# A change to a kernel

A Trainium2 kernel in raw Bass. Each change is traced through the code before it is run; then its result is given, and at the end why.

## The inputs

From the reference program:

~~~python
kernel_name = 'mk_macaron_d2_jaxref_r8_9049d6'
~~~

The reference program's inputs, by name, type and shape:

~~~text
L0_attn_x: float32 [2, 512, 256]
L0_attn_Wq: float32 [128, 256]
L0_attn_Wk: float32 [128, 256]
L0_attn_Wv: float32 [256, 256]
L0_attn_Wo: float32 [256, 256]
L0_ffn_lut: float32 [16]
L0_ffn_gate_idx: int32 [688, 256]
L0_ffn_up_idx: int32 [688, 256]
L0_ffn_down_idx: int32 [256, 688]
L1_attn_in_proj_w: float32 [1344, 256]
L1_attn_conv_w: float32 [768, 4]
L1_attn_conv_b: float32 [768]
L1_attn_dt_bias: float32 [64]
L1_attn_A_log: float32 [64]
L1_attn_D: float32 [64]
L1_attn_norm_weight: float32 [512]
L1_attn_out_proj_w: float32 [256, 512]
L1_ffn_SU_ug: float32 [256]
L1_ffn_SU_dp: float32 [1024]
L1_ffn_Wscale_ug: float32 [2048]
L1_ffn_Wscale_dp: float32 [256]
L1_ffn_W_up: float32 [1024, 256]
L1_ffn_W_gate: float32 [1024, 256]
L1_ffn_W_down: float32 [256, 1024]
~~~

## The kernel

This version passes the check below. Parts that the changes do not touch are left out, as marked.

~~~python
import concourse.bass as bass
from concourse import mybir
from contextlib import ExitStack
import numpy as np
B = 2
S = 512
D = 256
P = 128
T = S // P
KD = D // P
INTER0 = 688
M0 = -(-INTER0 // P)
LAST0 = INTER0 - (M0 - 1) * P
LUT = 16
INTER1 = 1024
M1 = INTER1 // P
HEADS = 128
TOPK = 32
# ... lines 19 to 24 stand in the diff
HP = DI // NH
CONVC = 768
CT = CONVC // P
DCONV = 4
LEVELS = 7
NCUM = LEVELS + 3
# ... lines 31 to 37 stand in the diff
    out, rest = [], list(second)
    for i, step in enumerate(first):
        out.append(step)
        if rest and (i + 1) % every == 0:
            out += rest.pop(0)
    return out + sum(rest, [])
def schedule():
    def norm(p):
        return [("stats", p), ("xhat", p), ("front", p)]
    def units(p, m0=0, m1=None):
        return [("unit", p, m) for m in range(m0, TILES_OF[PHASES[p][0]] if m1 is None else m1)]
    def end(p):
        return [("tail", p), ("resid", p)]
    pool_lookups = [("lookpool", i, q) for i in range(DOWN_DVE, M0 // 2) for q in range(4)]
    out = norm(0) + [("look", 0)] + norm(1) + pool_lookups + [("butterfly",), ("look", 1), ("foldug", 0)]
    for m in range(M0):
        out += units(0, m, m + 1)
        out += [("look", m + 2)] if m + 2 < M0 else [("lookdown", m + 2 - M0)]
        out += [("foldug", m + 1)] + (units(1, m, m + 1) if m < 4 else [])
    out += [("foldug", 7)]
# ... lines 58 to 88 stand in the diff
    for m in range(1, M1):
        out += ([("wsplit", m + 4)] if m + 4 < M1 else []) + units(6, m, m + 1)
        out += [("front", 7)] if m == 4 else []
    out += units(7, 0, 1) + end(6) + [("stats", 8), ("xhat", 8)] + units(7, 1, 3) + [("front", 8)]
    def scan_front(b, fill):
        return [("dt", b)] + [("conv", b, c) for c in range(3)] + fill[0] + [("ratio", b)] \
# ... lines 95 to 106 left out
    def single(steps):
        return [[step] for step in steps]
    out += scan_front(0, [[], units(7, 3, 4), units(7, 4, 5)])
    out += weave(scan_levels(0), single(units(7, 5)) + [end(7), [("stats", 9), ("xhat", 9)], [("front", 9)]], 8)
    out += scan_end(0)
    out += scan_front(1, [end(8) + [("stats", 10), ("xhat", 10)], [("front", 10)] + units(10, 0, 1), units(10, 1, 2)])
    out += weave(scan_levels(1), single(units(10, 2)), 6)
    out += scan_end(1) + end(9) + [("stats", 11), ("xhat", 11)] + end(10) + [("front", 11)] + units(11) + end(11)
    return out
def in_parts(p):
    return p >= 4 and PHASES[p][0] in TILES_OF
# ... lines 118 to 123 stand in the diff
    while had.shape[0] < P:
        had = np.block([[had, had], [had, -had]]).astype(np.float32)
    t = np.arange(P)
    cum = np.zeros((NCUM, P, P), np.float32)
    pair = np.zeros((LEVELS, P, P), np.float32)
    r, c = np.meshgrid(t, t, indexing="ij")
    for lv in range(LEVELS):
        half = 1 << lv
        mid = (c // (2 * half)) * 2 * half + half
        right = c >= mid
        cum[lv] = np.where(right, (r >= mid) & (r <= c), (r > c) & (r < mid))
        pair[lv] = (r // (2 * half) == c // (2 * half)) & right & (r < mid)
# ... lines 136 to 158 stand in the diff
        count[bank] += 1
        uses[name] = (bank, count[bank])
    def scan(*name):
        use(4 + ring[0] % 4, *name)
        ring[0] += 1
    for kind, *at in SCHEDULE:
        if kind == "front":
            for k in range(KD):
                use(6 + k, "xT", at[0], k)
        elif kind == "foldug":
            use(at[0] % 4, kind, *at)
        elif kind == "folddn":
            use(4 + at[0] % 2, kind, *at)
        elif kind == "unit":
            slot = 6 if at[0] == 4 else 2 * (UNITS.index(tuple(at)) % 2)
            use(slot, "gate", *at)
            use(slot + 1, "up", *at)
        elif kind == "tail":
            for j in range(2):
                use(4 + j, "tail", at[0], j)
        elif kind == "proj":
            for i, n in enumerate(PROJ):
                use(i % 4, n, at[0])
        elif kind == "qt":
            use(4, "qt", at[0])
# ... lines 184 to 195 stand in the diff
            for k in range(2):
                use(6 + k, "oT", at[0], k)
        elif kind == "G":
            scan("G", at[0])
            scan("BT", at[0])
# ... lines 201 to 207 stand in the diff
    f32, f32r, bf16 = mybir.dt.float32, mybir.dt.float32r, mybir.dt.bfloat16
    i32, u32 = mybir.dt.int32, mybir.dt.uint32
    ALU, ACT = mybir.AluOpType, mybir.ActivationFunctionType
    AX = mybir.AxisListType
    USES = psum_uses()
    ctx = ExitStack()
    with ctx:
        def sb(name, shape, dt=f32):
            return ctx.enter_context(nc.sbuf_tensor(name, shape, dt))
# ... lines 217 to 219 left out
                with nc.sbuf_tensor(name, shape, dt) as handle:
                    handles.append(handle)
            return handles + [sb(*tensors[-1])]
        def sem(name):
            return ctx.enter_context(nc.semaphore(name))
        bank = [ctx.enter_context(nc.psum_tensor(f"bank{i}", [P, 512], f32)) for i in range(8)]
# ... lines 226 to 232 stand in the diff
        XT, XTH = zip(*[overlaid((f"XT{b}", [P, KD, S], f32), (f"XTH{b}", [P, KD, S], f32r)) for b in range(B)])
        STAT = sb("STAT", [P, T, 6])
        MV = sb("MV", [P, T, 2])
        VEPS = sb("VEPS", [P, T])
        RSTD = sb("RSTD", [P, T])
        NHALF = sb("NHALF", [P, T])
        WUGL, WGUH, WGHOST = overlaid(("WUGL", [P, M1, KD, 2, P], f32r), ("WGUH", [P, 2 * KD * INTER0], f32r),
                                      ("WGHOST", [P, 2 * KD * INTER0 + M0 * D], f32))
# ... lines 241 to 244 left out
        HT = [sb(f"HT{b}", [P, M1, S]) for b in range(B)]
        SG = [sb(f"SG{i}", [P, S]) for i in range(2)]
        WSUG = sb("WSUG", [P, 2 * M1])
        WSUG16 = sb("WSUG16", [P, 2 * M1])
        SUUG = sb("SUUG", [P, KD])
        SUDP = sb("SUDP", [P, M1])
# ... lines 251 to 253 left out
        CW = sb("CW", [P, CT, DCONV])
# ... lines 255 to 259 left out
        XTLB, LOWS, U = overlaid(("XTL", [P, B, KD, S], f32r), ("LOWS", [P, B * KD * S + 2 * KD * INTER0], f32r), ("U", [P, USIZE], f32))
        XTL = [XTLB[:, b] for b in range(B)]
        WGUL = LOWS[:, B * KD * S:]
        cur = [0]
        def part(n):
            cur[0] += n
            assert cur[0] <= USIZE, cur[0]
            return U[:, cur[0] - n:cur[0]]
        def ht(b, at, n):
            return HT[b][:, :, :].rearrange("p a b -> p (a b)")[:, at:at + n]
        NIDX = 2 * KD * INTER0 + M0 * D
# ... lines 271 to 275 left out
        MASK = [part(CHUNK) for _ in range(4)]
        SEL = [part(CHUNK) for _ in range(7)]
        TERM = [part(CHUNK) for _ in range(2)]
        WUGRAW = [part(2 * INTER1) for _ in range(KD)]
        WDNRAW = [part(4 * D) for _ in range(2)]
        BUTTER = [part(4 * D) for _ in range(2)]
# ... lines 282 to 285 left out
        V = [[[part(S) for _ in range(2)] for _ in range(SETS)] for _ in range(B)]
        cur_v = B * KD * S + 2 * KD * INTER0
        HIGHG = [U[:, cur_v + i * CHUNK:cur_v + (i + 1) * CHUNK] for i in range(2)]
        assert cur_v + 2 * CHUNK <= cur[0]
        QS = [[part(S) for _ in range(SETS)] for _ in range(B)]
        KEYS = [[part(S) for _ in range(SETS)] for _ in range(B)]
        QM = [part(S) for _ in range(B)]
        TOP = part(TOPK)
        IDX8 = part(TOPK)
        IA, IB = part(TOPK), part(TOPK)
        IAF, IBF = part(TOPK), part(TOPK)
        EXPO = [part(TOPK) for _ in range(2)]
        IAT, IBT = part(TOPK), part(TOPK)
        VB = ht(0, 0, 2 * S)
        OHC = ht(0, 2 * S, G32 * 32 // 2).bitcast(bf16)
        OHA = ht(0, 4 * S, G32 * 16)
        OHB = part(G32 * 4 * 32 // 2).bitcast(bf16)
# ... lines 303 to 311 stand in the diff
        OT = part(2 * S)
        OTMP = part(D // SETS)
        cur[0] = B * KD * S
        WIN = part(KD * 1344).rearrange("p (k n) -> p k n", k=KD)
        XC = part(CT * S).rearrange("p (c s) -> p c s", c=CT)
        ZS = part(T * DI).rearrange("p (t n) -> p t n", t=T)
        XTOK = part(T * DI).rearrange("p (t n) -> p t n", t=T)
        XDT = [ht(b, 4 * S, T * DI).rearrange("p (t n) -> p t n", t=T) for b in range(B)]
# ... lines 320 to 325 left out
        W = [part(DI) for _ in range(3)]
        Y = part(DI)
        RF = [part(DI) for _ in range(2)]
        DTU, DTR = RF[0][:, 0:T * NH], RF[0][:, T * NH:2 * T * NH]
        DTP, DTQ = RF[1][:, 0:T * NH], RF[1][:, T * NH:2 * T * NH]
        ST = [part(DI) for _ in range(2)]
# ... lines 332 to 342 left out
        tables_in = sem("tables_in")
# ... lines 344 to 373 left out
        oh_zero = sem("oh_zero")
        onehot_ready = sem("onehot_ready")
        vb_ready = sem("vb_ready")
        v_rest_ready = sem("v_rest_ready")
        v3_ready = sem("v3_ready")
# ... lines 379 to 385 stand in the diff
        dtabs_ready = sem("dtabs_ready")
        dtexp_ready = sem("dtexp_ready")
        ratio_ready = sem("ratio_ready")
        da_ready = sem("da_ready")
        xdt_ready = sem("xdt_ready")
# ... lines 391 to 395 left out
        def full(eng, *name):
            i, n = USES[name]
            eng.wait_ge(bank_full[i], n)
            return bank[i]
        def emptied(*name):
            return bank_free[USES[name][0]]
        def copied(eng, *name):
            i, n = USES[name]
            eng.wait_ge(bank_free[i], n)
        SPLIT = [s[1] for s in SCHEDULE if s[0] == "front" and in_parts(s[1])]
        def ghost_tile(m):
            return slice(m * CHUNK, m * CHUNK + 2 * KD * (LAST0 if m == M0 - 1 else P))
        def weights_of(w, m):
            return w[:, :, :].rearrange("p k (h n) -> p k h n", h=2)[:, :, :, m * P:(m + 1) * P]
        def looked_up(eng):
            eng.wait_ge(ghost_w, M0 + DOWN_DVE)
            eng.wait_ge(ghost_w_pool, M0 // 2 - DOWN_DVE)
        @block.sync
        def _(sp):
            sp.dma_start(X[:, 0:T, :], x[0:S, :].rearrange("(t p) d -> p t d", p=P)).then_inc(x_in[0], 16)
# ... lines 416 to 418 left out
            sp.dma_start(X[:, T:2 * T, :], x[S:2 * S, :].rearrange("(t p) d -> p t d", p=P)).then_inc(x_in[1], 16)
# ... lines 420 to 422 left out
            sp.dma_start(dn[:, 0:(M0 - 1) * D].rearrange("p (m n) -> p m n", n=D),
                         down_idx[0:(M0 - 1) * P, :].rearrange("(m p) n -> p m n", p=P)).then_inc(down_idx_in, 16)
            sp.dma_start(dn[0:LAST0, (M0 - 1) * D:M0 * D], down_idx[(M0 - 1) * P:INTER0, :]).then_inc(down_idx_in, 16)
            looked_up(sp)
            sp.dma_start(WQKV, w_qkv).then_inc(attn_w_in, 16)
# ... lines 428 to 444 left out
        def _(pool):
            pool.memset(IDX[:, 2 * KD * INTER0 + (M0 - 1) * D:NIDX], 0.0).then_inc(idx_zero, 1)
            steps = [0]
            def link(ins):
                steps[0] += 1
                ins.then_inc(pool_step, 1)
                pool.wait_ge(pool_step, steps[0])
# ... lines 452 to 466 left out
            def butterfly():
# ... lines 468 to 480 left out
                nc.gpsimd.tensor_scalar(WSUG16[:, :], WSUG[:, :], 1.0 / 16.0, None, ALU.mult).then_inc(small_ready, 1)
# ... lines 482 to 484 left out
            def clear():
# ... lines 486 to 488 left out
                for i in range(2):
                    nc.gpsimd.memset(VM[i], 0.0).then_inc(oh_zero, 1)
# ... lines 491 to 502 left out
            def time_steps(b):
# ... lines 504 to 514 left out
                link(nc.gpsimd.tensor_tensor(DTA.rearrange("p (t h) -> p t h", t=T), v3,
                                             NEGA[:, :].unsqueeze(1).to_broadcast([P, T, NH]), ALU.mult))
                nc.gpsimd.tensor_scalar(DTA, DTA, -1.0, None, ALU.mult).then_inc(da_ready, 1)
            def weighted(b, t, lv):
                if (t, lv) == (0, 0):
                    for i in range(NCUM // 2):
                        copied(pool, "cum", b, i)
# ... lines 522 to 525 left out
                if n >= 3:
                    full(pool, *wname(n - 3))
                xd = XDT[b][:, t, :].rearrange("p (h c) -> p h c", c=HP)
                ft = F.rearrange("p (i t h) -> p i t h", i=NCUM, t=T)[:, tab, t, :]
                nc.gpsimd.tensor_tensor(W[n % 3].rearrange("p (h c) -> p h c", c=HP), xd,
                                        ft.unsqueeze(2).to_broadcast([P, NH, HP]), ALU.mult).then_inc(w_ready, 1)
            for kind, *at in SCHEDULE:
                if kind == "stats":
# ... lines 534 to 539 left out
                elif kind == "folddn":
                    i = at[0]
                    copied(pool, "folddn", i)
                    nc.gpsimd.tensor_tensor(WDN[:, 2 * i:2 * i + 2, :], WDN[:, 2 * i:2 * i + 2, :],
                                            WSDP.unsqueeze(1).to_broadcast([P, 2, D]),
                                            ALU.mult).then_inc(fold_scaled, 1)
                elif kind == "clear":
                    clear()
                elif kind == "turn":
# ... lines 549 to 564 stand in the diff
                    weighted(*at)
                elif kind == "st":
                    weighted(at[0], at[1], LEVELS)
                elif kind == "rr":
                    pool.wait_ge(ss_ready, T * (at[0] + 1))
                    link(nc.gpsimd.tensor_scalar(SSM, SS, 1.0 / DI, EPS, ALU.mult, ALU.add))
                    nc.gpsimd.tensor_tensor(RR, SSM, NHALF[:, :], ALU.pow).then_inc(rr_ready, 1)
        @block.scalar
        def _(act):
            steps = [0]
            def link(ins):
                steps[0] += 1
                ins.then_inc(act_step, 1)
                act.wait_ge(act_step, steps[0])
            act.dma_start(CST[:, 0:C_CUM], cst[:, 0:C_CUM]).then_inc(cst_in, 16)
# ... lines 580 to 595 left out
            act.dma_start(CST[:, C_CUM:C_ALL], cst[:, C_CUM:C_ALL]).then_inc(tables_in, 16)
            def take_xT(p):
                kind, b = PHASES[p]
                for k in range(KD):
                    src = full(act, "xT", p, k)
                    if in_parts(p):
                        nc.scalar.activation(XTH[b][:, k, :], src[:, :], ACT.Copy).then_inc(xT_high, 1)
                    else:
                        nc.scalar.activation(XT[b][:, k, :], src[:, :], ACT.Copy).then_inc(emptied("xT", p, k), 1)
            def high_ghost(m):
                if m == 0:
                    act.wait_ge(vb_ready, 2 * (B * SETS - 1) + 1)
                at = ghost_tile(m)
                high = HIGHG[m % 2][:, 0:at.stop - at.start].bitcast(f32r)
                nc.scalar.activation(high, WGU[:, at], ACT.Copy).then_inc(g_high, 1)
                act.wait_ge(g_low, m + 1)
                nc.scalar.activation(WGUH[:, at], high, ACT.Copy).then_inc(g_split, 1)
            def high_weights(m):
                if m == 0:
                    full(act, "up", 5, M0 - 1)
                nc.scalar.activation(HIGH[m % 2].bitcast(f32r), weights_of(WUG, m), ACT.Copy).then_inc(w_high, 1)
                act.wait_ge(w_low, m + 1)
# ... lines 618 to 635 stand in the diff
                rows = LAST0 if (kind == "F0" and m == M0 - 1) else P
                if u >= 2:
                    copied(act, "up", *UNITS[u - 2])
                src = full(act, "gate", p, m)
                if kind == "F0":
                    ins = nc.scalar.activation(SG[u % 2][0:rows, :], src[0:rows, :], ACT.Silu)
                else:
                    if m == 0:
                        act.wait_ge(small_ready, 1)
# ... lines 645 to 667 stand in the diff
            for kind, *at in SCHEDULE:
                if kind == "front":
                    take_xT(*at)
                elif kind == "foldug":
                    c, n = at[0] // 4, at[0] % 4
                    if at[0] == 0:
                        act.wait_ge(small_in, 16 * 11)
                    src = full(act, "foldug", *at)
                    nc.scalar.activation(WUG[:, c, n * 512:(n + 1) * 512], src[:, :], ACT.Copy,
                                         scale=SUUG[:, c:c + 1]).then_inc(emptied("foldug", *at), 1)
                elif kind == "folddn":
                    i = at[0]
                    src = full(act, "folddn", i)
                    link(nc.scalar.activation(WDN[:, 2 * i, :], src[:, 0:D], ACT.Copy, scale=SUDP[:, 2 * i:2 * i + 1]))
                    nc.scalar.activation(WDN[:, 2 * i + 1, :], src[:, D:2 * D], ACT.Copy,
                                         scale=SUDP[:, 2 * i + 1:2 * i + 2]).then_inc(emptied("folddn", i), 1)
                elif kind == "clear":
                    act.wait_ge(nega_ready, 16)
                    nc.scalar.activation(NEGA[:, :], NEGA[:, :], ACT.Exp).then_inc(nega_ready, 1)
                elif kind == "gsplit":
                    high_ghost(*at)
                elif kind == "wsplit":
                    high_weights(*at)
                elif kind == "unit":
# ... lines 692 to 699 stand in the diff
                        src = full(act, "oT", at[0], k)
                        nc.scalar.activation(ot[:, k, :], src[:, :], ACT.Copy).then_inc(emptied("oT", at[0], k), 1)
                elif kind == "conv":
                    b, c = at
                    src = full(act, "conv", b, c)
                    nc.scalar.activation(XC[:, c, :], src[:, :], ACT.Identity, bias=CB[:, c:c + 1],
                                         scale=CW[:, c, DCONV - 1:DCONV]).then_inc(conv_ready, 1)
                    if c >= 1:
                        silu_conv(b, c - 1)
                elif kind == "dt":
                    b = at[0]
                    act.wait_ge(dtabs_ready, b + 1)
                    nc.scalar.activation(DTU, DTA, ACT.Exp, scale=-1.0).then_inc(dtexp_ready, 1)
                elif kind == "z":
                    if at[1] == 0:
                        silu_conv(at[0], CT - 1)
                    src = full(act, "z", *at)
                    nc.scalar.activation(ZS[:, at[1], :], src[:, :], ACT.Silu).then_inc(emptied("z", *at), 1)
                elif kind == "G":
                    src = full(act, "BT", *at)
                    nc.scalar.activation(BT, src[:, :], ACT.Copy).then_inc(emptied("BT", *at), 1)
                elif kind == "xt":
                    src = full(act, "xt", *at)
                    nc.scalar.activation(XTOK[:, at[1], :], src[:, :], ACT.Copy).then_inc(emptied("xt", *at), 1)
                elif kind == "cum":
                    b, i = at
                    src = full(act, "cum", b, i)
                    nc.scalar.activation(F[:, i * 2 * T * NH:(i + 1) * 2 * T * NH], src[:, :], ACT.Exp)\
                      .then_inc(emptied("cum", b, i), 1)
# ... lines 729 to 734 left out
                elif kind == "yT":
                    b, t = at
                    src = full(act, "yT", b, t)
                    nc.scalar.activation(YT[b][:, t, :], src[:, :], ACT.Copy).then_inc(emptied("yT", b, t), 1)
        @block.vector
        def _(dve):
            steps = [0]
            def link(ins):
                steps[0] += 1
                ins.then_inc(dve_step, 1)
                dve.wait_ge(dve_step, steps[0])
# ... lines 746 to 768 left out
            def stats(p):
# ... lines 770 to 779 left out
            def xhat(p):
# ... lines 781 to 786 left out
                for t in range(T):
                    nc.vector.tensor_scalar(XH[:, t, :], X[:, b * T + t, :], MV[:, t, 0:1], RSTD[:, t:t + 1],
                                            ALU.subtract, ALU.mult).then_inc(xhat_ready, 1)
            def low_xT(p):
                b = PHASES[p][1]
                for k in range(KD):
                    src = full(dve, "xT", p, k)
                    dve.wait_ge(xT_high, KD * SPLIT.index(p) + k + 1)
                    nc.vector.tensor_tensor(XTL[b][:, k, :], src[:, :], XTH[b][:, k, :].bitcast(f32),
                                            ALU.subtract).then_inc(emptied("xT", p, k), 1)
# ... lines 797 to 808 left out
            def residual(p):
# ... lines 810 to 812 left out
                for j in range(2):
# ... lines 814 to 821 left out
                    else:
                        scale = {"F0": 0.5, "A": 1.0, "F1": 0.5 / 32.0}[kind]
                        xs = X[:, b * T + 2 * j:b * T + 2 * j + 2, :].rearrange("p t d -> p (t d)")
                        ins = nc.vector.scalar_tensor_tensor(xs, src[:, :], scale, xs, ALU.mult, ALU.add)
                    if j == 0:
                        ins.then_inc(emptied("tail", p, 0), 1)
                        dve.wait_ge(emptied("tail", p, 0), USES[("tail", p, 0)][1])
                    else:
                        ins.then_inc(emptied("tail", p, 1), 1)
                        dve.wait_ge(emptied("tail", p, 1), USES[("tail", p, 1)][1])
            iota_b = IOTA.unsqueeze(1).to_broadcast([P, G32, 32])
            iota_a = CST[:, C_IOTA:C_IOTA + 16].unsqueeze(1).to_broadcast([P, G32, 16])
            def pick_keys(n, r):
# ... lines 835 to 837 left out
                keys = KEYS[b][s]
# ... lines 839 to 843 left out
                else:
                    nc.vector.tensor_scalar(EXPO[n % 2], TOP, TOP[:, 0:1], None, ALU.subtract).then_inc(top_ready, 1)
                    dve.wait_ge(top_ready, n + 1)
            def one_hots(n):
                b, s = n // SETS, n % SETS
                idx = IDX8.bitcast(u32)
                if n == 0:
                    dve.wait_ge(tables_in, 16)
# ... lines 852 to 866 left out
                for k in range(4):
                    rows = slice(32 * k, 32 * k + 32)
# ... lines 869 to 885 left out
            def pick_values(n):
# ... lines 887 to 889 left out
                for i in range(2):
# ... lines 891 to 894 left out
                    ins.then_inc(emptied("gat", n, i), 1)
# ... lines 896 to 911 left out
            def combine(n, t):
# ... lines 913 to 927 left out
                nc.vector.tensor_tensor(tm, sums[:, :, :, 3:5], four(RD).unsqueeze(3).to_broadcast(to), ALU.mult)\
                    .then_inc(emptied("ot", n, t), 1)
# ... lines 930 to 932 left out
            def ffn_unit(p, m):
                kind, b = PHASES[p]
                u = UNITS.index((p, m))
                rows = LAST0 if (kind == "F0" and m == M0 - 1) else P
# ... lines 937 to 945 left out
                ins.then_inc(emptied("up", p, m), 1)
            def heads(ap):
# ... lines 948 to 951 left out
            def time_steps(b):
                src = full(dve, "dt", b)
                v3 = DTV.rearrange("p (t h) -> p t h", t=T)
                nc.vector.tensor_tensor(v3, src[:, 0:T * NH].rearrange("p (t h) -> p t h", t=T),
                                        DTB[:, :].unsqueeze(1).to_broadcast([P, T, NH]), ALU.add)\
                    .then_inc(emptied("dt", b), 1)
                copied(dve, "dt", b)
                nc.vector.tensor_scalar(DTA.bitcast(i32), DTV.bitcast(i32), 0x7FFFFFFF, None, ALU.bitwise_and).then_inc(dtabs_ready, 1)
            def mask_products(b):
# ... lines 961 to 969 left out
                ins.then_inc(emptied("G", b), 1)
# ... lines 971 to 978 left out
            def span(name, t, i, tab):
                src = full(dve, *name)
                nc.vector.tensor_tensor(heads(RF[i % 2]), heads(src[:, :]), spread(tab, t), ALU.mult).then_inc(emptied(*name), 1)
# ... lines 982 to 988 left out
            def state(b, t):
                src = full(dve, "st", b, t)
                if t == 0:
                    nc.vector.tensor_copy(ST[0], src[:, :]).then_inc(emptied("st", b, t), 1)
                else:
                    link(nc.vector.tensor_tensor(heads(ST[t % 2]), heads(ST[(t - 1) % 2]), spread(LEVELS + 2, t), ALU.mult))
                    nc.vector.tensor_tensor(ST[t % 2], ST[t % 2], src[:, :], ALU.add).then_inc(emptied("st", b, t), 1)
                copied(dve, "st", b, t)
            for kind, *at in SCHEDULE:
# ... lines 998 to 1022 left out
                elif kind == "qt":
                    src = full(dve, "qt", *at)
                    nc.vector.tensor_scalar(QM[at[0]], src[:, :], 0.0, None, ALU.is_gt).then_inc(emptied("qt", *at), 1)
# ... lines 1026 to 1037 left out
                elif kind == "conv":
# ... lines 1039 to 1047 left out
                    ins.then_inc(emptied("conv", b, c), 1)
                elif kind == "dt":
                    time_steps(*at)
                elif kind == "ratio":
# ... lines 1052 to 1054 left out
                    nc.vector.tensor_tensor(DTR, DTU, DTP, ALU.mult).then_inc(ratio_ready, 1)
                elif kind == "G":
                    mask_products(*at)
                elif kind == "xt":
# ... lines 1059 to 1062 left out
                    nc.vector.tensor_tensor(heads(XDT[b][:, t, :]), heads(XTOK[:, t, :]),
                                            v3[:, t, :].unsqueeze(2).to_broadcast([P, NH, HP]), ALU.mult).then_inc(xdt_ready, 1)
# ... lines 1065 to 1074 left out
                elif kind == "yg":
# ... lines 1076 to 1079 left out
                    nc.vector.tensor_tensor(XTOK[:, t, :], Y, ZS[:, t, :], ALU.mult).then_inc(yg_ready, 1)
                    dve.wait_ge(yg_ready, T * b + t + 1)
        @block.tensor
        def _(pe):
            def begin(*name):
                i, n = USES[name]
                if n > 1:
                    pe.wait_ge(bank_free[i], n - 1)
                return bank[i]
            def done(ins, *name):
                ins.then_inc(bank_full[USES[name][0]], 1)
            def front(p):
# ... lines 1092 to 1114 left out
            def ffn_unit(p, m):
                kind, b = PHASES[p]
                rows = LAST0 if (kind == "F0" and m == M0 - 1) else P
# ... lines 1118 to 1126 left out
                for i, name in enumerate(("gate", "up")):
                    dst = begin(name, p, m)
                    terms = []
                    for k in range(KD):
                        x_high, x_low = XTH[b][:, k, :], XTL[b][:, k, :]
                        if kind == "F0":
                            at = m * CHUNK + (i * KD + k) * rows
                            at = slice(at, at + rows)
                            if p < B:
                                terms += [(WGU[:, at], XT[b][:, k, :])]
                                continue
# ... lines 1138 to 1143 left out
                    for t, (w, xt) in enumerate(terms):
                        ins = nc.tensor.matmul(dst[0:rows, :], w, xt, start=(t == 0), stop=(t == len(terms) - 1))
                    done(ins, name, p, m)
            def gather(n):
                pe.wait_ge(onehot_ready, n + 1)
                pe.wait_ge(v3_ready, n + 1)
                v3 = [v.rearrange("p (c a g) -> p c a g", c=2, a=16) for v in V3]
                for i in range(2):
                    dst = begin("gat", n, i)
                    for g in range(16):
                        gg = 16 * i + g
                        for k in range(3):
# ... lines 1156 to 1182 stand in the diff
                dst = begin("ot", n, t)
                for j in range(4):
                    ins = nc.tensor.transpose(dst[:, j * P:(j + 1) * P], OC[:, j, t * P:(t + 1) * P], IDENT)
                done(ins, "ot", n, t)
            def tail(p):
                kind, b = PHASES[p]
                if kind == "F0":
                    if p == 0:
                        looked_up(pe)
                    for m in range(M0):
                        copied(pe, "up", p, m)
                    rows = [LAST0 if m == M0 - 1 else P for m in range(M0)]
                    terms = [(lambda t, m=m: HT[b][0:rows[m], m, t * P:(t + 1) * P], WDOWN[0:rows[m], m * D:(m + 1) * D]) for m in range(M0)]
                if kind == "F1":
                    pe.wait_ge(fold_scaled, 4)
                    for m in range(M1):
                        copied(pe, "up", p, m)
                    terms = [(lambda t, m=m: HT[b][:, m, t * P:(t + 1) * P], WDN[:, m, :]) for m in range(M1)]
                if kind == "A":
                    copied(pe, "oT", b, 0)
                    copied(pe, "oT", b, 1)
                    terms = [(lambda t, k=k: OT[:, k * S + t * P:k * S + (t + 1) * P], WO[:, k, :]) for k in range(2)]
                if kind == "M":
                    pe.wait_ge(small_ready, 2)
                    for t in range(T):
                        copied(pe, "yT", b, t)
                    terms = [(lambda t, c=c: YT[b][:, t, c * P:(c + 1) * P], WOUT[:, c, :]) for c in range(4)]
                for j in range(2):
                    dst = begin("tail", p, j)
# ... lines 1212 to 1215 left out
                    done(ins, "tail", p, j)
            pe.wait_ge(cst_in, 16)
            for kind, *at in SCHEDULE:
                if kind == "front":
                    front(*at)
                elif kind == "foldug":
# ... lines 1222 to 1225 left out
                    dst = begin("foldug", i)
# ... lines 1227 to 1229 left out
                    done(ins, "foldug", i)
                elif kind == "folddn":
# ... lines 1232 to 1234 left out
                    dst = begin("folddn", i)
                    done(nc.tensor.matmul(dst[:, :], HAD, BUTTER[i // 2][:, (i % 2) * 2 * D:(i % 2 + 1) * 2 * D],
# ... lines 1237 to 1239 left out
                elif kind == "tail":
                    tail(*at)
                elif kind == "proj":
                    for k in range(KD):
                        copied(pe, "xT", B + at[0], k)
                    projections(*at)
                elif kind == "qt":
# ... lines 1247 to 1254 stand in the diff
                    b = at[0]
                    pe.wait_ge(oh_ready, T * SETS * (b + 1))
                    for k in range(2):
                        dst = begin("oT", b, k)
                        for t in range(T):
                            ins = nc.tensor.transpose(dst[:, t * P:(t + 1) * P], OH[:, t * D + k * P:t * D + (k + 1) * P], IDENT)
                        done(ins, "oT", b, k)
                elif kind == "conv":
                    b, c = at
                    dst = begin("conv", b, c)
# ... lines 1265 to 1267 left out
                    done(ins, "conv", b, c)
                elif kind == "dt":
                    b = at[0]
                    for k in range(KD):
                        copied(pe, "xT", 4 * B + b, k)
                    pe.wait_ge(win_in, 16)
                    dst = begin("dt", b)
# ... lines 1275 to 1278 left out
                    done(ins, "dt", b)
                elif kind == "z":
                    b, t = at
                    dst = begin("z", b, t)
# ... lines 1283 to 1285 left out
                    done(ins, "z", b, t)
# ... lines 1287 to 1305 left out
                elif kind == "cum":
                    b, i = at
                    if i == 0:
                        pe.wait_ge(da_ready, b + 1)
                        pe.wait_ge(tables_in, 16)
# ... lines 1311 to 1315 left out
                elif kind == "lev":
# ... lines 1317 to 1321 left out
                    dst = begin("lev", b, t, lv)
                    pe.wait_ge(w_ready, n + 1)
                    col = (t * LEVELS + lv) * P
                    done(nc.tensor.matmul(dst[:, :], GM[:, col:col + P], W[n % 3], start=True, stop=True), "lev", b, t, lv)
                elif kind == "off":
                    b, t = at
                    dst = begin("off", b, t)
                    copied(pe, "st", b, t - 1)
                    done(nc.tensor.matmul(dst[:, :], XC[:, 5, t * P:(t + 1) * P], ST[(t - 1) % 2],
                                          start=True, stop=True), "off", b, t)
                elif kind == "st":
                    b, t = at
                    n = wcount(b, t, LEVELS)
                    dst = begin("st", b, t)
                    pe.wait_ge(w_ready, n + 1)
                    done(nc.tensor.matmul(dst[:, :], BT[:, t * P:(t + 1) * P], W[n % 3], start=True, stop=True), "st", b, t)
                elif kind == "yT":
                    b, t = at
                    pe.wait_ge(yg_ready, T * b + t + 1)
                    dst = begin("yT", b, t)
                    for c in range(4):
                        ins = nc.tensor.transpose(dst[:, c * P:(c + 1) * P], XTOK[:, t, c * P:(c + 1) * P], IDENT)
                    done(ins, "yT", b, t)
def kernel(**inputs):
    import concourse.bacc as _bacc
    from concourse.bass_utils import run_bass_kernel_spmd as _run
    inp = {k: np.asarray(v) for k, v in inputs.items()}
    def rows(w, k):
        return np.ascontiguousarray(w.reshape(k, P, -1).transpose(1, 0, 2))
    def spread(v):
        return np.ascontiguousarray(np.broadcast_to(v, (P, v.shape[0])))
    def dup(w, s):
# ... lines 1354 to 1360 stand in the diff
    gu_idx = np.concatenate([rows(inp[name][m * P:(m + 1) * P].T, KD).reshape(P, -1)
                             for m in range(M0) for name in ("L0_ffn_gate_idx", "L0_ffn_up_idx")], axis=1)
    w_up, w_gate = inp["L1_ffn_W_up"], inp["L1_ffn_W_gate"]
    arrays = {
        "x": inp["L0_attn_x"].reshape(B * S, D),
# ... lines 1366 to 1369 left out
        "w_ug": np.concatenate([w_up, w_gate], axis=0).T.reshape(KD, P, 2 * INTER1),
        "w_dn": inp["L1_ffn_W_down"].T.reshape(2, 4, P, D).transpose(0, 2, 1, 3),
        "su_ug": inp["L1_ffn_SU_ug"].reshape(KD, P).T,
        "su_dp": inp["L1_ffn_SU_dp"].reshape(M1, P).T,
        "ws_ug": inp["L1_ffn_Wscale_ug"].reshape(2 * M1, P).T,
        "ws_dp": spread(inp["L1_ffn_Wscale_dp"]),
        "w_qkv": rows(w_qkv, KD),
        "w_qt": rows(wq[order].T, KD),
        "w_o": rows(w_o, 2),
        "w_in": rows(inp["L1_attn_in_proj_w"].T, KD),
        "conv_w": rows(inp["L1_attn_conv_w"], CT),
        "conv_b": inp["L1_attn_conv_b"].reshape(CT, P).T,
# ... lines 1382 to 1384 left out
        "norm_w": inp["L1_attn_norm_weight"].reshape(4, P).T,
        "w_out": rows(inp["L1_attn_out_proj_w"].T, 4),
# ... lines 1387 to 1389 left out
    for name, a in arrays.items():
        a = np.ascontiguousarray(a)
# ... lines 1392 to 1397 left out
~~~

## The check

Each version is built for the chip and then run in the instruction-level simulator with its race detector on. The run must end, and the outputs must be finite and agree with the reference within bounds. A version can fail by a data race, a semaphore race, a deadlock, NaN or inf, wrong values, a read of memory that it has not written, or a refusal by the build. The simulator fills memory that was never written with NaN and refuses most reads of bytes that still belong to an earlier tile.

## Change 1, to the kernel above

~~~diff
--- before.py
+++ after.py
@@ -19,6 +19,7 @@
 ROUNDS = TOPK // 8
 SETS = 2
 GR = 16
+QUADS = GR // 4
 G32 = 32
 DI = 512
 NH = 64
@@ -31,7 +32,6 @@
 EPS = 1e-5
 LOWEST = -3.0e38
 DOWN_DVE = 2
-LAG = 2
 PHASES = [(kind, b) for kind in ("F0", "A", "F0", "F1", "M", "F1") for b in range(B)]
 TILES_OF = {"F0": M0, "F1": M1}
 def weave(first, second, every):
@@ -58,31 +58,34 @@
     out += end(0) + [("stats", 2), ("xhat", 2), ("folddn", 0)] + units(1, 4, 5) + [("front", 2)]
     out += [("folddn", i) for i in range(1, 4)] + [("clear",), ("proj", 0)]
     out += [("keys", 0, 0), ("turn", 0), ("keys", 0, 1), ("split", 0), ("keys", 0, 2), ("keys", 0, 3)] + units(1, 5)
-    out += [("qt", 0), ("hots", 0)] + end(1) + [("stats", 3), ("xhat", 3), ("gather", 0), ("front", 3)]
+    out += [("qt", 0), ("hots", 0)] + end(1) + [("stats", 3), ("xhat", 3), ("perm", 0), ("gather", 0), ("front", 3)]
     out += [("keys", 1, 0), ("keys", 1, 1), ("values", 0), ("turn", 1), ("keys", 1, 2), ("keys", 1, 3), ("proj", 1), ("split", 1), ("hots", 1), ("qt", 1)]
-    for n in range(2 * SETS):
-        for g in range(GR + LAG):
-            out += [("att", n, g)]
-            if n and 1 <= g <= T:
-                out += [("ot", n - 1, g - 1)]
-            if g == 6 and n + 1 < 2 * SETS:
-                out += [("gather", n + 1)]
-            if n + 2 < 2 * SETS and g in (2, 4, 6, 8):
-                out += [("keys", n + 2, (g - 2) // 2)]
-            if g == 9 and n + 1 < 2 * SETS:
-                out += [("values", n + 1)]
-            if g == 10 and n + 2 < 2 * SETS:
-                out += [("turn", n + 2)]
-            if g == 12 and n + 2 < 2 * SETS:
-                out += [("split", n + 2), ("hots", n + 2)]
-            if n == 2 and g == 10:
-                out += [("oT", 0), ("tail", 2), ("resid", 2), ("stats", 4), ("xhat", 4)]
-            if n == 3 and g < M0:
-                out += [("gsplit", g)]
-            if n == 2 and g == 15:
-                out += [("front", 4)]
-            if n == 3 and g >= 5 and g % 2 == 1 and (g - 5) // 2 < M0:
-                out += units(4, (g - 5) // 2, (g - 5) // 2 + 1)
+    for k in range(2 * SETS * QUADS + 1):
+        n, i = divmod(k, QUADS)
+        if n < 2 * SETS:
+            out += [("arg", n, i)]
+        if k:
+            out += [("pv", (k - 1) // QUADS, (k - 1) % QUADS)]
+        if n == 2 * SETS:
+            break
+        if i == 0 and n + 2 < 2 * SETS:
+            out += [("keys", n + 2, 0), ("keys", n + 2, 1)]
+        if i == 1:
+            out += [("ot", n - 1, t) for t in range(T)] if n else []
+            out += [("perm", n + 1), ("gather", n + 1)] if n + 1 < 2 * SETS else []
+        if i == 2:
+            out += [("keys", n + 2, 2), ("keys", n + 2, 3)] if n + 2 < 2 * SETS else []
+            out += [("values", n + 1)] if n + 1 < 2 * SETS else []
+        if i == 3 and n + 2 < 2 * SETS:
+            out += [("turn", n + 2), ("split", n + 2), ("hots", n + 2)]
+        if n == 2 and i == 1:
+            out += [("oT", 0), ("tail", 2), ("resid", 2), ("stats", 4), ("xhat", 4)]
+        if n == 2 and i == 2:
+            out += [("gsplit", m) for m in range(3)]
+        if n == 2 and i == 3:
+            out += [("front", 4)] + [("gsplit", m) for m in range(3, M0)]
+        if n == 3:
+            out += units(4, (0, 2, 4, 5)[i], (2, 4, 5, 6)[i])
     out += [("ot", 3, t) for t in range(T)] + [("oT", 1), ("tail", 3), ("resid", 3), ("tail", 4), ("stats", 5), ("xhat", 5)]
     out += [("resid", 4), ("front", 5), ("stats", 6), ("xhat", 6)] + units(5, 0, 2) + [("front", 6)] + units(5, 2)
     out += [("wsplit", m) for m in range(5)] + [("tail", 5), ("resid", 5), ("stats", 7)] + units(6, 0, 1) + [("xhat", 7)]
@@ -118,6 +121,10 @@
 SCHEDULE = schedule()
 NORMS = [s[1] for s in SCHEDULE if s[0] == "stats"]
 UNITS = [s[1:] for s in SCHEDULE if s[0] == "unit"]
+def quad_heads():
+    p = np.arange(P)
+    quad, i, m = p // 32, p // 4 % 4, p % 4
+    return 32 * (m // 2) + 2 * (4 * i + quad) + m % 2
 def constants():
     ident = np.eye(P, dtype=np.float32)
     had = np.array([[1.0]], np.float32)
@@ -136,23 +143,27 @@
     cum[LEVELS] = r <= c
     cum[LEVELS + 1] = r > c
     cum[LEVELS + 2] = 1.0
-    rows = t
-    q, g = (rows // 32) % 2, rows % 32
-    slot = np.zeros((P, GR, 4), np.float32)
-    slot[rows, g // 2, 2 * q + g % 2] = 1.0
+    quad, sign, i, m = t // 32, t // 16 % 2, t // 4 % 4, t % 4
+    slot = np.zeros((P, QUADS, 4), np.float32)
+    slot[t, i, m] = 1.0
+    perm = np.zeros((P, P), np.float32)
+    perm[64 * sign + quad_heads(), t] = 1.0
+    side = (1.0 - 2.0 * sign).astype(np.float32)[:, None]
     iota32 = np.broadcast_to(np.arange(32, dtype=np.float32), (P, 32))
     return np.concatenate([
         ident, had, -had,
         cum.transpose(1, 0, 2).reshape(P, -1),
         pair.transpose(1, 0, 2).reshape(P, -1),
-        slot.reshape(P, -1), iota32,
+        slot.reshape(P, -1), iota32, perm, side,
     ], axis=1).astype(np.float32)
 C_ID, C_H, C_NH = 0, P, 2 * P
 C_CUM = 3 * P
 C_PAIR = C_CUM + NCUM * P
 C_SLOT = C_PAIR + LEVELS * P
-C_IOTA = C_SLOT + GR * 4
-C_ALL = C_IOTA + 32
+C_IOTA = C_SLOT + QUADS * 4
+C_PERM = C_IOTA + 32
+C_SIDE = C_PERM + P
+C_ALL = C_SIDE + 1
 def psum_uses():
     uses, count, ring = {}, [0] * 8, [0]
     def use(bank, *name):
@@ -184,12 +195,13 @@
         elif kind == "gather":
             for i in range(2):
                 use(6 + i, "gat", at[0], i)
-        elif kind == "att":
-            n, g = at
-            if g < GR:
-                use(4 + g % 2, "arg", n, g)
-            if g % 4 == 2 and g < GR:
-                use(g // 4, "O", n, g // 4)
+        elif kind == "perm":
+            use(6, kind, *at)
+        elif kind == "arg":
+            for quad in range(4):
+                use(quad, "arg", *at, quad)
+        elif kind == "pv":
+            use(4 + at[1] % 2, "O", *at)
         elif kind == "ot":
             use(6 + at[1] % 2, kind, *at)
         elif kind == "oT":
@@ -201,7 +213,6 @@
         elif kind in ("conv", "dt", "z", "xt", "cum", "lev", "off", "st", "yT"):
             scan(kind, *at)
     return uses
-COPY_AT = {6: 0, 10: 1, 14: 2, 17: 3}
 PROJ = ("k0", "v00", "v01", "k1", "v10", "v11", "q0", "q1")
 def program(nc, x, cst, gu_idx, down_idx, lut, w_ug, w_dn, su_ug, su_dp, ws_ug, ws_dp,
             w_qkv, w_qt, w_o, w_in, conv_w, conv_b, dt_bias, a_log, skip_d, norm_w, w_out, out):
@@ -226,7 +237,9 @@
         CST = sb("CST", [P, C_ALL])
         IDENT = CST[:, C_ID:C_ID + P]
         HAD, NHAD = CST[:, C_H:C_H + P], CST[:, C_NH:C_NH + P]
-        SLOT = CST[:, C_SLOT:C_SLOT + GR * 4]
+        SLOT = CST[:, C_SLOT:C_SLOT + QUADS * 4]
+        PERM = CST[:, C_PERM:C_PERM + P]
+        SIDE = CST[:, C_SIDE:C_SIDE + 1]
         IOTA = CST[:, C_IOTA:C_IOTA + 32]
         X = sb("X", [P, B * T, D])
         XH = sb("XH", [P, T, D])
@@ -303,9 +316,10 @@
         V3 = [part(S).bitcast(bf16) for _ in range(3)]
         PR = ht(0, 5 * S, G32 * 2 * 16)
         VS = part(G32 * 2)
-        AW = [part(GR * P) for _ in range(2)]
+        AW = [part(QUADS * P) for _ in range(2)]
+        EXPOP = [part(TOPK) for _ in range(2)]
         VM = [part(GR * 32) for _ in range(2)]
-        E = [ht(1, (5 + i) * S, S) for i in range(3)]
+        E = [ht(1, (4 + i) * S, S) if i < 4 else part(S) for i in range(8)]
         OC = ht(1, 0, 4 * S).rearrange("p (j s) -> p j s", j=4)
         OH = part(T * D)
         RD, R1 = part(P // SETS), part(P // SETS)
@@ -379,7 +393,6 @@
         top_ready = sem("top_ready")
         aw_ready = sem("aw_ready")
         vm_ready = sem("vm_ready")
-        e_used = sem("e_used")
         oh_ready = sem("oh_ready")
         conv_ready = sem("conv_ready")
         xc_ready = sem("xc_ready")
@@ -549,16 +562,16 @@
                     split_values(at[0], 1)
                 elif kind == "split":
                     split_values(at[0], 2)
-                elif kind == "hots":
+                elif kind == "perm":
                     n = at[0]
-                    pool.wait_ge(top_ready, n + 1)
+                    copied(pool, "perm", n)
                     if n == 0:
                         pool.wait_ge(tables_in, 16)
                     if n >= 2:
                         full(pool, "O", n - 2, 3)
                     aw = AW[n % 2].rearrange("p (g j) -> p g j", j=32)
-                    nc.gpsimd.tensor_tensor(aw, EXPO[n % 2].unsqueeze(1).to_broadcast([P, GR * 4, 32]),
-                                            SLOT.unsqueeze(2).to_broadcast([P, GR * 4, 32]), ALU.mult).then_inc(aw_ready, 1)
+                    nc.gpsimd.tensor_tensor(aw, EXPOP[n % 2].unsqueeze(1).to_broadcast([P, QUADS * 4, 32]),
+                                            SLOT.unsqueeze(2).to_broadcast([P, QUADS * 4, 32]), ALU.mult).then_inc(aw_ready, 1)
                 elif kind == "ratio":
                     time_steps(*at)
                 elif kind == "lev":
@@ -618,18 +631,20 @@
                 nc.scalar.activation(weights_of(WUGH, m), HIGH[m % 2].bitcast(f32r), ACT.Copy).then_inc(w_split, 1)
             def take_projections(b):
                 lo, hi = slice(0, 64), slice(64, P)
+                if b == 0:
+                    act.wait_ge(tables_in, 16)
                 for name in PROJ:
                     src = full(act, name, b)
                     s = int(name[1])
+                    if name[0] == "q":
+                        nc.scalar.activation(QS[b][s], src[:, :], ACT.Relu, scale=SIDE).then_inc(emptied(name, b), 1)
+                        continue
                     if name[0] == "k":
-                        dst, func, scale = KEYS[b][s], ACT.Copy, -1.0
-                    elif name[0] == "v":
-                        dst, func, scale = V[b][s][int(name[2])], ACT.Copy, 1.0
+                        dst, scale = KEYS[b][s], -1.0
                     else:
-                        dst, func, scale = QS[b][s], ACT.Relu, -1.0
-                    top = dst[lo, :] if name[0] == "q" else dst[lo, ::-1]
-                    link(nc.scalar.activation(top, src[lo, :], func))
-                    nc.scalar.activation(dst[hi, :], src[hi, :], func, scale=scale).then_inc(emptied(name, b), 1)
+                        dst, scale = V[b][s][int(name[2])], 1.0
+                    link(nc.scalar.activation(dst[lo, ::-1], src[lo, :], ACT.Copy))
+                    nc.scalar.activation(dst[hi, :], src[hi, :], ACT.Copy, scale=scale).then_inc(emptied(name, b), 1)
             def silu_gate(p, m):
                 kind = PHASES[p][0]
                 u = UNITS.index((p, m))
@@ -645,23 +660,18 @@
                     ins = nc.scalar.activation(SG[u % 2][:, :], src[:, :], ACT.Silu,
                                                scale=WSUG16[:, M1 + m:M1 + m + 1])
                 ins.then_inc(emptied("gate", p, m), 1)
-            def attend(n, g):
-                if g < GR:
-                    k = n * GR + g
-                    if k >= 3:
-                        n3, g3 = divmod(k - 3, GR)
-                        if g3 % 4 == 3:
-                            full(act, "O", n3, g3 // 4)
-                        else:
-                            act.wait_ge(e_used, k - 2 - (k - 2) // 4)
-                    src = full(act, "arg", n, g)
-                    nc.scalar.activation(E[k % 3], src[:, :], ACT.Exp).then_inc(emptied("arg", n, g), 1)
-                j = COPY_AT.get(g)
-                if j is not None:
-                    if n and j == 0:
-                        full(act, "ot", n - 1, T - 1)
-                    src = full(act, "O", n, j)
-                    nc.scalar.activation(OC[:, j, :], src[:, :], ACT.Copy).then_inc(emptied("O", n, j), 1)
+            def exponentials(n, i):
+                k = n * QUADS + i
+                if k >= 2:
+                    full(act, "O", (k - 2) // QUADS, (k - 2) % QUADS)
+                for quad in range(4):
+                    src = full(act, "arg", n, i, quad)
+                    nc.scalar.activation(E[4 * (k % 2) + quad], src[:, :], ACT.Exp).then_inc(emptied("arg", n, i, quad), 1)
+            def take_sums(n, i):
+                if n and i == 0:
+                    full(act, "ot", n - 1, T - 1)
+                src = full(act, "O", n, i)
+                nc.scalar.activation(OC[:, i, :], src[:, :], ACT.Copy).then_inc(emptied("O", n, i), 1)
             def silu_conv(b, c):
                 copied(act, "conv", b, c)
                 nc.scalar.activation(XC[:, c, :], XC[:, c, :], ACT.Silu).then_inc(xc_ready, 1)
@@ -692,8 +702,16 @@
                     silu_gate(*at)
                 elif kind == "proj":
                     take_projections(*at)
-                elif kind == "att":
-                    attend(*at)
+                elif kind == "perm":
+                    n = at[0]
+                    if n >= 2:
+                        act.wait_ge(aw_ready, n - 1)
+                    src = full(act, "perm", n)
+                    nc.scalar.activation(EXPOP[n % 2], src[:, 0:TOPK], ACT.Copy).then_inc(emptied("perm", n), 1)
+                elif kind == "arg":
+                    exponentials(*at)
+                elif kind == "pv":
+                    take_sums(*at)
                 elif kind == "oT":
                     ot = OT.rearrange("p (k n) -> p k n", k=2)
                     for k in range(2):
@@ -1156,27 +1174,33 @@
                             ins = nc.tensor.matmul(dst[:, g * 32:(g + 1) * 32], OHB[:, gg * P:(gg + 1) * P],
                                                    v3[k][:, :, :, gg], start=(k == 0), stop=(k == 2))
                     done(ins, "gat", n, i)
-            def attend(n, step):
+            def reorder(n):
+                pe.wait_ge(top_ready, n + 1)
+                if n == 0:
+                    pe.wait_ge(tables_in, 16)
+                dst = begin("perm", n)
+                done(nc.tensor.matmul(dst[:, 0:TOPK], PERM, EXPO[n % 2], start=True, stop=True), "perm", n)
+            def scores(n, i):
                 b, s = n // SETS, n % SETS
-                if step == 0:
+                if i == 0:
                     pe.wait_ge(aw_ready, n + 1)
+                    copied(pe, f"q{s}", b)
+                for quad in range(4):
+                    dst = begin("arg", n, i, quad)
+                    heads = slice(32 * quad, 32 * quad + 32)
+                    done(nc.tensor.matmul(dst[:, :], AW[n % 2][heads, i * P:(i + 1) * P], QS[b][s][heads, :],
+                                          start=True, stop=True), "arg", n, i, quad)
+            def weigh(n, i):
+                if i == 0:
                     pe.wait_ge(vm_ready, n + 1)
-                    copied(pe, f"q{s}", b)
-                if step < GR:
-                    dst = begin("arg", n, step)
-                    done(nc.tensor.matmul(dst[:, :], AW[n % 2][:, step * P:(step + 1) * P], QS[b][s],
-                                          start=True, stop=True), "arg", n, step)
-                if step >= LAG:
-                    g = step - LAG
-                    copied(pe, "arg", n, g)
-                    dst = begin("O", n, g // 4) if g % 4 == 0 else bank[USES[("O", n, g // 4)][0]]
-                    at = 32 * (g % 4)
-                    ins = nc.tensor.matmul(dst[at:at + 32, :], VM[n % 2][:, g * 32:(g + 1) * 32], E[(n * GR + g) % 3],
-                                           start=True, stop=True)
-                    if g % 4 == 3:
-                        done(ins, "O", n, g // 4)
-                    else:
-                        ins.then_inc(e_used, 1)
+                for quad in range(4):
+                    copied(pe, "arg", n, i, quad)
+                dst = begin("O", n, i)
+                for quad in range(4):
+                    g = 4 * i + quad
+                    ins = nc.tensor.matmul(dst[32 * quad:32 * quad + 32, :], VM[n % 2][:, g * 32:(g + 1) * 32],
+                                           E[4 * ((n * QUADS + i) % 2) + quad], start=True, stop=True)
+                done(ins, "O", n, i)
             def turn_sums(n, t):
                 if t == 0:
                     copied(pe, "O", n, 3)
@@ -1247,8 +1271,12 @@
                     queries(*at)
                 elif kind == "gather":
                     gather(*at)
-                elif kind == "att":
-                    attend(*at)
+                elif kind == "perm":
+                    reorder(*at)
+                elif kind == "arg":
+                    scores(*at)
+                elif kind == "pv":
+                    weigh(*at)
                 elif kind == "ot":
                     turn_sums(*at)
                 elif kind == "oT":
@@ -1354,7 +1382,7 @@
         return np.concatenate([w[64 * s:64 * s + 64]] * 2, axis=0).T
     wq, wk, wv = inp["L0_attn_Wq"], inp["L0_attn_Wk"], inp["L0_attn_Wv"]
     wvh = wv.reshape(HEADS, 2, D)
-    w_qkv = np.concatenate([dup(wq, 0), dup(wq, 1), dup(wk, 0), dup(wk, 1)]
+    w_qkv = np.concatenate([wq[64 * s + quad_heads()].T for s in range(SETS)] + [dup(wk, 0), dup(wk, 1)]
                            + [dup(wvh[:, c], s) for s in range(SETS) for c in range(2)], axis=1)
     order = np.array([64 * s + 32 * q + 2 * g + e for s in range(SETS) for g in range(GR) for q in range(2) for e in range(2)])
     w_o = inp["L0_attn_Wo"].T.reshape(HEADS, 2, D)[order].reshape(D, D)
~~~

### Trace

1. Hunks in order.
 - `QUADS = 4` added; `LAG`, `COPY_AT` and the semaphore `e_used` removed.
 - `schedule()`: 18-step `att` loop replaced by 17 trips of `arg`/`pv`; `perm` added; `keys`, `ot`, `gather`, `values`, `turn`, `oT`, `tail`, `resid`, `gsplit`, `front 4` and units of phase 4 moved.
 - `quad_heads`, constants `slot`, `perm`, `side`; `C_PERM`, `C_SIDE`, `C_ALL`.
 - `psum_uses`: `perm` on bank 6, `arg` on banks 0-3, `O` on 4 and 5.
 - Views `SLOT`, `PERM`, `SIDE`; buffers `AW` smaller, `EXPOP` new, `E` three to eight.
 - Pool: `hots` branch becomes `perm`. ACT: projections, `exponentials`, `take_sums`, `perm`. PE: `reorder`, `scores`, `weigh`. Host: query columns of `w_qkv`.

2. Constants. The widths are 3·128 + 10·128 + 7·128 + 16 + 32 + 128 + 1, which equals `C_ALL`. The columns from `C_CUM` on arrive under `tables_in`. PE waits for that at `reorder(0)`, and ACT waits at `take_projections(0)` before `scale=SIDE`. Each new reader is covered.

3. Do the permuted heads still match? Row t has quad t//32, sign, i, m. `perm[64 * sign + quad_heads(), t]` brings EXPO row 64·sign + head to row t, and the query weights use the same `quad_heads()`. Relu with SIDE ±1 gives relu(q) and relu(-q), as the two halves did before. Head 32(m//2) + 2(4i+quad) + m%2 belongs to group g = 4i+quad, and its old slot 2q + g%2 is m. The output rows 32·quad in bank use i are the old `32 * (g % 4)` in `g // 4`. The values agree.

4. Row tiles. `AW[n % 2][heads, i*P:(i+1)*P]` and `QS[b][s][heads, :]` start at 0, 32, 64 or 96, positions that the Trainium skill's TensorE page allows. Could two row tiles meet in one bank, which that skill's PSUM page forbids? The four quads write banks 0, 1, 2 and 3, and a later user passes `begin`, which waits for the previous emptying. In `weigh`, the four outputs lie in four quadrants of one bank, so each `start=True` clears only its own.

5. Buffer `E`. Trip k writes set k%2; `full(act, "O", ...)` for k-2 precedes it, so PE has finished that set. On the read side, `copied(pe, "arg", n, i, quad)` precedes each matmul. `EXPOP[n % 2]` is rewritten after `act.wait_ge(aw_ready, n - 1)`. `AW[n % 2]` is rewritten after `full(pool, "O", n - 2, 3)`, whose matmuls follow the scores of n-2 on PE, where matmuls complete in order. `EXPO[n % 2]` is rewritten by keys(n+2,3). Before that, DVE needs gat(n), which PE makes after perm(n).

6. Space. `AW` falls by 3072 words; `EXPOP` adds 64 and four new E parts add 2048, so the sequence shrinks by 960. The shifted `VM` is zeroed at `clear`, behind `copied(pool, "folddn", i)` for all four; the memset's own waits are left out.

7. Main loop, early trips. k=0: arg(0,0), keys(2,0), keys(2,1). k=1: arg(0,1), pv(0,0), perm(1), gather(1). k=2: arg(0,2), pv(0,1), keys(2,2), keys(2,3), values(1). Between gather(1) and values(1), banks 6 and 7 have no other user. ACT at pv(1,0) waits for ot(0,3); PE issues ot(0) after weigh(1,0), which needs no later ACT work, so this closes.

8. Middle trip, k=9, so n=2, i=1. The list receives arg(2,1), pv(2,0), ot(1,0..3), perm(3), gather(3). The later `if n == 2 and i == 1` then appends oT(0), tail(2), resid(2), stats(4), xhat(4). values(3) comes only in k=10, from `("values", n + 1)` under `i == 2`. Does something in between need the banks that gather(3) fills?

9. Bank uses. `use(6 + i, "gat", ...)` takes banks 6 and 7. The next use of each is `use(6 + k, "oT", ...)`. On PE, `begin("oT", b, k)` runs `pe.wait_ge(bank_free[i], n - 1)`, so it needs gat(3,0), then gat(3,1), emptied. Their emptying is `ins.then_inc(emptied("gat", n, i), 1)` in DVE's `pick_values`. The DVE dispatch line is left out; the name, and `values` being absent from the printed ACT and PE branches, tie that function to `values`.

10. DVE order. resid(2) stands in DVE's queue before values(3). `residual` consumes `src` for the tail and increments `emptied("tail", p, 0)`. The line fetching `src` is left out, but the data is tail(2,0), written by PE. PE issues tail(2) only after oT(0), and `tail` of kind A also waits for `copied(pe, "oT", b, 0)`.
 The cycle is: PE at oT(0) waits for values(3) on DVE; DVE at resid(2) waits for tail(2) on PE, behind oT(0). Both queues are in order, so neither moves.

11. Could another increment release bank 6? Each use has one emptying, and `bank_free[6]` must count every earlier use, gat(3,0) included; perm(3) on ACT supplies only its own. In the old loop, gather stood at g = 6, values at g = 9 and oT at g = 10, in that order. At start-up, front(3) also follows gather(0) on banks 6 and 7, but DVE reaches values(0) without needing front(3), so only the new place closes a loop.

12. Remaining places. gsplit at n=2 keeps its `vb_ready` wait of 7, and turn(3) is scheduled in trip k=7. Units of phase 4 use banks 6 and 7 after front(4), with gate and up emptied by ACT and DVE in turn. Neither adds an earlier fault.

13. Weighing. Arithmetic, new buffers and PSUM placement hold. The wait cycle at n=2, i=1 is certain on every schedule, resting on `values` being where DVE empties `gat`. The forecast is a deadlock in the third attention set.

Verdict before the run: it deadlocks (chance of passing: 5 in 100).

### Result

The version deadlocked.

~~~text
DeadlockException: Deadlock detected!
simulate(): machine quiescent with 36 timeline(s) still parked — deadlock:
  core 0 I-1857: parked on SemWait { wait: SyncWait { sync_type: semaphore, id: 104, ant_name: Some("bank_full4"), wait_mode: sem_ge_imm, wait_value: Some(12), wait_reg: None }, receive_overhead_ns: 7 }
  core 0 I-222: parked on SemWait { wait: SyncWait { sync_type: semaphore, id: 138, ant_name: Some("var_ready"), wait_mode: sem_ge_imm, wait_value: Some(5), wait_reg: None }, receive_overhead_ns: 35 }
[cut]
~~~

## Trying a fix

Step 10 found this cycle. Counting bank 4 uses, `pv` (2,0) is the eleventh and `tail` 2 the twelfth, so `bank_full4` at 12 is the wait of `resid` 2. The second printed line, `var_ready` at 5, fits the fifth `stats`, phase 4, queued behind it. The list is cut.

~~~diff
--- before.py
+++ after.py
@@ -79,5 +79,5 @@
         if i == 3 and n + 2 < 2 * SETS:
             out += [("turn", n + 2), ("split", n + 2), ("hots", n + 2)]
-        if n == 2 and i == 1:
+        if n == 2 and i == 2:
             out += [("oT", 0), ("tail", 2), ("resid", 2), ("stats", 4), ("xhat", 4)]
         if n == 2 and i == 2:
~~~

The `oT` block now follows `values` 3 in trip 10, so banks 6 and 7 can be emptied before `oT` 0, and DVE empties them before `resid` 2. `tail` 2 then follows `pv` (2,1) and precedes `pv` (2,2); `psum_uses` recounts banks 4 and 5. `xhat` 4 still precedes `front` 4, and `gsplit` 0 follows without a new cycle. No space changes. What remains is a race on reused buffers in left-out lines that the deadlock hid. Chance of passing: 80 in 100.

The patched version passed the check.

The pass confirms that the only fault the check finds was the place of the `oT` block. The race on reused buffers that the try named as what remains did not show. The patched version was not run on a chip. The patch cures it and keeps the regrouped loop. It gives up issuing `oT` 0 through `xhat` 4 one trip earlier. Placing `values` 3 ahead of the block in trip 9 would break the cycle too (not run). Giving `bank_full4` to `resid` 2 rests on the left-out line that fetches `src`.

## Why change 1 failed

The deciding rule comes from the code: each compute engine runs `SCHEDULE` in order, and `begin` on PE waits until every earlier use of its bank is emptied.

Before the change, gather(3) stood at g = 6, values(3) at g = 9 and oT(0) at g = 10, so the emptying came ahead of the next user in every queue. A chip would hang too: the waits form a cycle in the code, and the Trainium skill has VectorE strictly in order and matmuls in program order.

The trace in hindsight. The forecast was right, and by the real cause. Steps 8 to 10 decided it, and they hold.

Steps 9 and 10 rested on left-out lines: the DVE dispatch of `values`, and the line in `residual` that fetches `src`. The count of `bank_full4` supports the second, and the patched version, with `values` 3 ahead of `oT` 0, agrees with the first. Step 6 left the memset's own waits open; the patched version passed with the race detector on. No second fault showed.

To carry over. When a schedule shared by in-order engines is regrouped, list each PSUM bank's uses in the new order, and check that the step emptying a use does not stand, on its engine, behind a step that needs the bank's next user or anything queued behind that user.
